# A change to a kernel

A Trainium2 kernel in Tile for eight cores. Each change is traced through the code before it is run; then its result is given, and at the end why.

## The inputs

From the reference program:

~~~python
kernel_name = 'mk_macaron_d1_jaxref_r8_138754'
~~~

The reference program's inputs, by name, type and shape, before any split over the cores:

~~~text
L0_attn_x: bfloat16 [2, 1024, 128]
L0_attn_Wq: bfloat16 [128, 128]
L0_attn_bq: bfloat16 [128]
L0_attn_Wk: bfloat16 [128, 1024]
L0_attn_bk: bfloat16 [1024]
L0_attn_Wv: bfloat16 [128, 1024]
L0_attn_bv: bfloat16 [1024]
L0_attn_Wo: bfloat16 [1024, 128]
L0_attn_bo: bfloat16 [128]
L0_attn_Wc: bfloat16 [8, 64]
L0_ffn_group_centroids: bfloat16 [8, 128]
L0_ffn_expert_centroids: bfloat16 [32, 128]
L0_ffn_bias: bfloat16 [32]
L0_ffn_wg: bfloat16 [32, 128, 256]
L0_ffn_wu: bfloat16 [32, 128, 256]
L0_ffn_wd: bfloat16 [32, 256, 128]
L0_ffn_sg: bfloat16 [128, 256]
L0_ffn_su: bfloat16 [128, 256]
L0_ffn_sd: bfloat16 [256, 128]
~~~

## The kernel

This version passes the check below. Parts that the changes do not touch are left out, as marked.

~~~python
import contextlib
import numpy as np
import concourse.bass as bass
from concourse import mybir
F32 = mybir.dt.float32
BF = mybir.dt.bfloat16
AF = mybir.ActivationFunctionType
OP = mybir.AluOpType
AX = mybir.AxisListType
R8 = ("core_a", "core_b", "hbm")
GROUPS = [list(range(8))]
E, G, H, D = 32, 8, 256, 128
CAP = 320
def input_shard_spec():
    return {
        "L0_attn_x": (None, R8, None),
        "L0_attn_Wq": (None, R8),
        "L0_attn_bq": (R8,),
        "L0_attn_Wk": (None, R8),
        "L0_attn_Wv": (None, R8),
    }
def kernel(tc, ins, outs):
# ... lines 23 to 34 stand in the diff
            for d in dmas:
                tc.add_manual_dep(d.ins, mm.ins.name, mybir.DependencyInfo(
                    mybir.DependencyClass.Sync, mybir.DependencyReason.DATA), reason="pace the weight loads")
        x_bf = cst.tile([128, 2, D], BF, name="x_bf")
        nc.sync.dma_start(out=x_bf[:], in_=ins["L0_attn_x"].rearrange("b p d -> p b d"))
        sgu = cst.tile([128, 2, H], BF, name="sgu")
        wg = cst.tile([128, E, H], BF, name="wg")
        wu = cst.tile([128, E, H], BF, name="wu")
        wd = cst.tile([128, E, 2, D], BF, name="wd")
        sd = cst.tile([128, 2, D], BF, name="sd")
        warm = cst.tile([128, 512], BF, name="warm")
        nc.vector.memset(warm[:], 0.0)
        dum = cst.tile([128, 1], F32, name="dum")
        nc.vector.memset(dum[:], 0.0)
        nc.scalar.activation(out=dum[:], in_=dum[:], func=AF.Silu)
        pwm = psA("pwm")
        for _ in range(18):
            nc.tensor.matmul(pwm[:], lhsT=warm[:, 0:128], rhs=warm[:], start=True, stop=True)
        cent_bf = cst.tile([G + E, D], BF, name="cent_bf")
# ... lines 54 to 57 left out
        bias_bf = cst.tile([128, E], BF, name="bias_bf")
        nc.scalar.dma_start(out=bias_bf[:], in_=ins["L0_ffn_bias"][:].unsqueeze(0).broadcast_to([128, E]))
        def wload(c0, c1):
            a = nc.sync.dma_start(out=wg[:, c0:c1, :], in_=ins["L0_ffn_wg"][c0:c1].rearrange("e d h -> d e h"))
            b = nc.sync.dma_start(out=wu[:, c0:c1, :], in_=ins["L0_ffn_wu"][c0:c1].rearrange("e d h -> d e h"))
            return [a, b]
        def wdload(c0, c1):
            return [nc.sync.dma_start(
                out=wd[:, c0:c1, :, :], in_=ins["L0_ffn_wd"][c0:c1].rearrange("e (p j) d -> p e j d", j=2))]
        wload(0, 2)
        wload(2, 4)
        wload(4, 8)
        wload(8, 12)
        wload(12, 14)
# ... lines 72 to 79 left out
        idb = cst.tile([128, 128], BF, name="idb")
        idf = cst.tile([128, 128], F32, name="idf")
        for t in (idb, idf):
            nc.gpsimd.memset(t[:], 0.0)
            nc.gpsimd.affine_select(out=t[:], in_=t[:], compare_op=OP.not_equal, fill=1.0, base=0,
                                    pattern=[[-1, 128]], channel_multiplier=1)
        cpow = cst.tile([128, 2], F32, name="cpow")
        nc.vector.memset(cpow[:], -0.5)
        ones_bf = cst.tile([128, 128], BF, name="ones_bf")
        nc.vector.memset(ones_bf[:], 1.0)
        ones8 = cst.tile([8, 128], F32, name="ones8")
        nc.vector.memset(ones8[:], 1.0)
        tri = cst.tile([128, 128], BF, name="tri")
        x0 = sb.tile([128, 2, D], F32, name="x0")
        def ln_stats(xt, bs, nm):
# ... lines 95 to 99 left out
            for k, b in enumerate(bs):
                nc.vector.bn_stats(out=s6[:, k, :], in_=xt[:, b, :])
            for k, b in enumerate(bs):
                nc.vector.bn_aggr(out=mv[:, k, :], in_=s6[:, k, :])
            nc.vector.tensor_scalar(out=ve[:], in0=mv[:, :, 1], scalar1=1e-5, scalar2=None, op0=OP.add)
            nc.gpsimd.tensor_tensor(out=rstd[:], in0=ve[:], in1=cpow[:, 0:n], op=OP.pow)
            return mv, rstd
        ch = cst.tile([128, G + E], BF, name="ch")
        cl = cst.tile([128, G + E], BF, name="cl")
        def centroids():
            n = G + E
            c6 = sb.tile([n, 6], F32, name="c6")
            cmv = sb.tile([n, 2], F32, name="cmv")
            cn = sb.tile([n, D], F32, name="cn")
            css = sb.tile([n, 1], F32, name="css")
            crn = sb.tile([n, 1], F32, name="crn")
            nc.vector.bn_stats(out=c6[:], in_=cent_bf[:])
            nc.vector.bn_aggr(out=cmv[:], in_=c6[:])
            nc.vector.scalar_tensor_tensor(out=css[:], in0=cmv[:, 0:1], scalar=cmv[:, 0:1], in1=cmv[:, 1:2], op0=OP.mult, op1=OP.add)
            nc.vector.tensor_scalar(out=css[:], in0=css[:], scalar1=float(D), scalar2=1e-24, op0=OP.mult, op1=OP.max)
            nc.gpsimd.tensor_tensor(out=crn[:], in0=css[:], in1=cpow[0:n, 0:1], op=OP.pow)
            nc.vector.tensor_scalar(out=cn[:], in0=cent_bf[:], scalar1=cmv[:, 0:1], scalar2=crn[:], op0=OP.subtract, op1=OP.mult)
            pc = psA("pc", [128, n])
            nc.tensor.transpose(pc[:], cn[:], idf[0:n, 0:n])
            nc.scalar.copy(out=ch[:], in_=pc[:])
            nc.vector.tensor_tensor(out=cl[:], in0=pc[:], in1=ch[:], op=OP.subtract)
        class Moe:
            def __init__(self, xt, bs, nm, n_early, prior=None, src=None):
                self.xt, self.bs, self.nm, self.n_early, self.prior = xt, bs, nm, n_early, prior
# ... lines 129 to 135 stand in the diff
                nm, n, W, xt = self.nm, self.n, self.W, self.src
                mv, rstd = ln_stats(xt, self.bs, nm)
                raw = xt is x_bf
                dt = BF if raw else F32
                ident = idb if raw else idf
                self.xT = sb.tile([128, W], BF, name="xT" + nm)
                if raw:
                    pr = self.misc("pr" + nm, [128, n, 128], BF)
                    for k, b in enumerate(self.bs):
                        nc.tensor.transpose(pr[:, k, :], xt[:, b, :], idb[:])
                    self.sT = [sb.tile([128, W], BF, name="xr" + nm)]
                    nc.scalar.copy(out=self.sT[0][:], in_=pr[:].rearrange("p k t -> p (k t)"))
                xh = sb.tile([128, n, D], dt, name="xh" + nm)
                for k, b in enumerate(self.bs):
                    nc.vector.tensor_scalar(out=xh[:, k, :], in0=xt[:, b, :], scalar1=mv[:, k, 0:1],
                                            scalar2=rstd[:, k:k + 1], op0=OP.subtract, op1=OP.mult)
                pT = self.misc("pT" + nm, [128, n, 128], dt)
                for k in range(n):
                    nc.tensor.transpose(pT[:, k, :], xh[:, k, :], ident[:])
                pTf = pT[:].rearrange("p k t -> p (k t)")
                nc.scalar.copy(out=self.xT[:], in_=pTf)
                if not raw:
                    xTl = sb.tile([128, W], BF, name="xTl" + nm)
                    nc.vector.tensor_tensor(out=xTl[:], in0=pTf, in1=self.xT[:], op=OP.subtract)
                    self.sT = [self.xT, xTl]
                n2 = sb.tile([128, n], F32, name="n2" + nm)
                self.inv = sb.tile([128, n], F32, name="inv" + nm)
                nc.gpsimd.tensor_tensor(out=n2[:], in0=rstd[:], in1=rstd[:], op=OP.mult)
                nc.gpsimd.tensor_tensor(out=n2[:], in0=n2[:], in1=mv[:, :, 1], op=OP.mult)
                nc.gpsimd.tensor_scalar(out=n2[:], in0=n2[:], scalar1=float(D), scalar2=1e-24, op0=OP.mult, op1=OP.max)
# ... lines 166 to 172 stand in the diff
                    pairs = [(self.sT[0], ch), (self.sT[0], cl)] + [(t, ch) for t in self.sT[1:]]
                    for q, (t, c) in enumerate(pairs):
                        nc.tensor.matmul(psc[:, k, :], lhsT=t[:, k * 128:(k + 1) * 128], rhs=c[:],
                                         start=(q == 0), stop=(q == len(pairs) - 1))
                sc = psc
                t8 = sb.tile([128, n, 8], F32, name="t8" + nm)
                pen = sb.tile([128, n, G], F32, name="pen" + nm)
                bp = sb.tile([128, n, E], F32, name="bp" + nm)
                mk = sb.tile([128, n, E], F32, name="mk" + nm)
                e8 = sb.tile([128, n, 8], F32, name="e8" + nm)
                msk = sb.tile([128, n, E], BF, name="msk" + nm)
                self.msk = msk
                for k in range(n):
                    nc.vector.max(out=t8[:, k, :], in_=sc[:, k, 0:G])
                for k in range(n):
                    nc.vector.tensor_scalar(out=pen[:, k, :], in0=sc[:, k, 0:G], scalar1=t8[:, k, 3:4], scalar2=-1e9,
                                            op0=OP.is_lt, op1=OP.mult)
                for k in range(n):
                    nc.vector.tensor_tensor(
                        out=bp[:, k, :].rearrange("p (g q) -> p g q", q=4),
                        in0=bias_bf[:].rearrange("p (g q) -> p g q", q=4),
                        in1=pen[:, k, :].unsqueeze(2).broadcast_to([128, G, 4]), op=OP.add)
                for k in range(n):
                    nc.vector.scalar_tensor_tensor(out=mk[:, k, :], in0=sc[:, k, G:], scalar=self.inv[:, k:k + 1],
                                                   in1=bp[:, k, :], op0=OP.mult, op1=OP.add)
                for k in range(n):
# ... lines 199 to 204 stand in the diff
                self.cnts = sb.tile([8, n * E], F32, name="cnts" + nm)
                nc.vector.tensor_copy(out=cnt[:], in_=pct[:])
                with tc.collective(replica_groups=GROUPS, shared_outs=[self.cnts[:]], sems=1) as cc:
                    (recv,) = cc.sems
                    inc = cc.remote_dma_broadcast_einops(self.cnts[:], cnt[:], remote_sem=recv, repeat="R p f -> S (R p) f")
                    cc.wait_inc(recv, inc, acquire=[self.cnts[:]])
                nb = sb.tile([128, n], F32, name="nb" + nm)
                nc.vector.tensor_scalar(out=nb[:], in0=e8[:, :, 0], scalar1=-0.5, scalar2=None, op0=OP.mult)
                th = sb.tile([128, n, E], F32, name="th" + nm)
                for k in range(n):
                    nc.scalar.activation(out=th[:, k, :], in_=mk[:, k, :], func=AF.Tanh, scale=0.5, bias=nb[:, k:k + 1])
                fl = lambda t: t[:].rearrange("p k e -> p (k e)")
                om = sb.tile([128, n, E], F32, name="om" + nm)
                ex = sb.tile([128, n, E], F32, name="ex" + nm)
                self.exs = sb.tile([128, n, E], F32, name="exs" + nm)
                den = sb.tile([128, n], F32, name="den" + nm)
                self.rden = sb.tile([128, n], F32, name="rden" + nm)
                nc.vector.tensor_scalar(out=om[:], in0=th[:], scalar1=-1.0, scalar2=1.0, op0=OP.mult, op1=OP.add)
                nc.vector.reciprocal(out=om[:], in_=om[:])
                nc.vector.scalar_tensor_tensor(out=fl(ex), in0=fl(th), scalar=1.0, in1=fl(om), op0=OP.add, op1=OP.mult)
                for k in range(n):
# ... lines 226 to 232 stand in the diff
                    mms = [(tri[:], self.msk[:, k, :]), (rmask[:], self.cnts[:, k * E:(k + 1) * E])]
                    if b == 1:
                        first = self.cnts[:, 0:E] if n == 2 else self.prior.cnts[:, 0:E]
                        mms.append((ones8[:], first))
                    for q, (l, r) in enumerate(mms):
                        nc.tensor.matmul(pos[:, k, :], lhsT=l, rhs=r, start=(q == 0), stop=(q == len(mms) - 1))
                fl = lambda t: t[:].rearrange("p k e -> p (k e)")
                gk = sb.tile([128, n, E], F32, name="gk" + nm)
# ... lines 241 to 246 stand in the diff
                gT = sb.tile([E, W], BF, name="gT" + nm)
                nc.vector.tensor_copy(out=gT[:], in_=pgt[:].rearrange("e k t -> e (k t)"))
# ... lines 249 to 255 stand in the diff
                w = c1 - c0
                m = len(es)
                N = m * 2 * w
                pgt = psA("pg")
                put = psA("pu")
                pg = pgt[:, 0:N].rearrange("p (e j t) -> p e j t", e=m, j=2)
                pu = put[:, 0:N].rearrange("p (e j t) -> p e j t", e=m, j=2)
                gated = es[0] is not None and es[0] >= self.n_early
                xg = None
                if gated:
                    xg = sb.tile([128, m, w], BF, name="xg", bufs=6)
                    e0 = es[0]
                    nc.gpsimd.tensor_tensor(out=xg[:], in0=self.xT[:, c0:c1].unsqueeze(1).broadcast_to([128, m, w]),
                                            in1=self.gb[:, e0:e0 + m, c0:c1], op=OP.mult)
                for k, e in enumerate(es):
                    wv_ = (sgu[:, 0, :] if e is None else wg[:, e, :]).rearrange("p (q j) -> p j q", j=2)
                    for j in range(2):
                        nc.tensor.matmul(pg[:, k, j, :], lhsT=wv_[:, j, :], rhs=self.xT[:, c0:c1], start=True, stop=True)
                for k, e in enumerate(es):
                    wv_ = (sgu[:, 1, :] if e is None else wu[:, e, :]).rearrange("p (q j) -> p j q", j=2)
                    for j in range(2):
                        self.last = nc.tensor.matmul(pu[:, k, j, :], lhsT=wv_[:, j, :], rhs=(xg[:, k, :] if gated else self.xT[:, c0:c1]),
                                         start=True, stop=True)
                s = sb.tile([128, 512], BF, name="s", bufs=4)
                nc.scalar.activation(out=s[:, 0:N], in_=pgt[:, 0:N], func=AF.Silu)
# ... lines 281 to 287 stand in the diff
                    nc.vector.tensor_tensor(out=h[:, 0:N], in0=s[:, 0:N], in1=u[:, 0:N], op=OP.mult)
                else:
                    nc.vector.tensor_tensor(out=h[:, 0:N], in0=s[:, 0:N], in1=put[:, 0:N], op=OP.mult)
                return h[:, 0:N].rearrange("p (e j t) -> p e j t", e=m, j=2), gated or es[0] is None
            def down(self, es, h, gated, c0, c1):
                w = c1 - c0
                m = len(es)
                if not gated:
                    hg = sb.tile([128, m, 2, w], BF, name="hg", bufs=3)
                    for k, e in enumerate(es):
                        nc.vector.tensor_tensor(out=hg[:, k], in0=h[:, k],
                                                in1=self.gb[:, e, c0:c1].unsqueeze(1).broadcast_to([128, 2, w]), op=OP.mult)
                    h = hg
                for k, e in enumerate(es):
                    for j in range(2):
                        wj = sd[:, j, :] if e is None else wd[:, e, j, :]
                        for t in range(w // 128):
                            b = self.bs[c0 // 128 + t]
# ... lines 306 to 352 stand in the diff
        bq = cst.tile([128, 2], BF, name="bq")
        wo = cst.tile([128, 8, D], BF, name="wo")
        bvT = cst.tile([128, 8], BF, name="bvT")
        bo = cst.tile([1, D], BF, name="bo")
        wcbd = cst.tile([128, 128], BF, name="wcbd")
        kw = cst.tile([128, 128], BF, name="kw")
        wqp = cst.tile([128, 2, 128], BF, name="wqp")
        bqp = cst.tile([128, 2], F32, name="bqp")
        kb = cst.tile([128, 1], F32, name="kb")
        bob = cst.tile([128, D], F32, name="bob")
        vsb = cst.tile([128, 16, 2, 65], BF, name="vsb")
        onef = cst.tile([1, 128], F32, name="onef")
        nc.gpsimd.memset(wcbd[:], 0.0)
        nc.gpsimd.memset(bq[:], 0.0)
        def attn_loads(mm):
            def ld(**kw):
                after([nc.sync.dma_start(**kw)], mm)
            with nc.allow_non_contiguous_dma(reason="small weights"):
                ld(out=wk[:], in_=ins["L0_attn_Wk"][:, :])
                ld(out=wv[:], in_=ins["L0_attn_Wv"][:, :])
                ld(out=wq[:], in_=ins["L0_attn_Wq"][:, :])
                ld(out=wo[:], in_=ins["L0_attn_Wo"].rearrange("(r k) d -> k r d", k=128))
                ld(out=bvT[:], in_=ins["L0_attn_bv"].rearrange("(r k) -> k r", k=128))
                ld(out=bo[:], in_=ins["L0_attn_bo"][:].unsqueeze(0))
                for h in range(2):
                    ld(out=wcbd[64 * h:64 * h + 64, 32 * h:32 * h + 8], in_=ins["L0_attn_Wc"].rearrange("d l -> l d"))
                    ld(out=bq[32 * h:32 * h + 8, h:h + 1], in_=ins["L0_attn_bq"][8 * h:8 * h + 8].unsqueeze(1))
        def attn_setup():
# ... lines 381 to 385 left out
                nc.gpsimd.tensor_copy(out=wqp[:, h, 32 * h:32 * h + 8], in_=wq[:, 8 * h:8 * h + 8])
            nc.gpsimd.tensor_copy(out=bqp[:], in_=bq[:])
            pw = psA("pw", [128, 128], BF)
            nc.tensor.transpose(pw[:], wk[:], idb[:])
            wkT = sb.tile([128, 128], BF, name="wkT")
            nc.scalar.copy(out=wkT[:], in_=pw[:])
            pk = psA("pk", [128, 128])
            nc.tensor.matmul(pk[:], lhsT=wkT[:], rhs=wcbd[:], start=True, stop=True)
            nc.scalar.copy(out=kw[:], in_=pk[:])
            pb = psA("pb", [1, 128])
            for r in range(8):
                nc.tensor.matmul(pb[:], lhsT=bvT[:, r:r + 1], rhs=wo[:, r, :], start=(r == 0), stop=(r == 7))
            br = sb.tile([1, 128], F32, name="br")
            nc.vector.tensor_tensor(out=br[:], in0=pb[:], in1=bo[:], op=OP.add)
            pbb = psA("pbb", [128, 128])
            nc.tensor.matmul(pbb[:], lhsT=onef[:], rhs=br[:], start=True, stop=True)
            nc.scalar.copy(out=bob[:], in_=pbb[:])
        hT = [cst.tile([128, 128], BF, name=f"hT{b}") for b in range(2)]
# ... lines 404 to 414 stand in the diff
                (recv,) = cc.sems
                inc = cc.remote_dma_broadcast_einops(hA[b][:], hT[b][:], remote_sem=recv, repeat="R p f -> S p R f")
# ... lines 417 to 447 stand in the diff
        kt = [cst.tile([128, 1024], BF, name=f"kt{b}") for b in range(2)]
        yT = [cst.tile([128, 1024], BF, name=f"yT{b}") for b in range(2)]
        yTr = [cst.tile([128, 8, 128], BF, name=f"yTr{b}") for b in range(2)]
        def proj(b):
            hf = hA[b][:].rearrange("p r t -> p (r t)")
            for c in range(2):
                cs = slice(c * 512, (c + 1) * 512)
                pkk = psA("pkk")
                nc.tensor.matmul(pkk[:], lhsT=kw[:], rhs=hf[:, cs], start=True, stop=True)
                nc.scalar.activation(out=kt[b][:, cs], in_=pkk[:], func=AF.Identity, bias=kb[:])
                for h in range(2):
                    pq = psA("pq")
                    nc.tensor.matmul(pq[:], lhsT=wqp[:, h, :], rhs=hf[:, cs], start=True, stop=True)
                    nc.vector.tensor_scalar(out=qm[b][:, c * 4:c * 4 + 4, h, :], in0=pq[:].rearrange("p (i t) -> p i t", i=4),
                                            scalar1=bqp[:, h:h + 1], scalar2=None, op0=OP.add)
                pv = psA("pv", [128, 4, 2, 64])
                for jj in range(4):
                    j8 = c * 4 + jj
# ... lines 466 to 509 stand in the diff
                inc = cc.remote_dma_broadcast_einops(yTr[b][:], yT[b][:].rearrange("p (s f) -> p s f", s=8), remote_sem=recv,
                                                     rearrange="R p S f -> S p R f")
# ... lines 512 to 570 stand in the diff
~~~

## The check

Each version is built for the chip and then run in the instruction-level simulator with its race detector on. The run must end, and the outputs must be finite and agree with the reference within bounds. A version can fail by a data race, a semaphore race, a deadlock, NaN or inf, wrong values, a read of memory that it has not written, or a refusal by the build. The simulator fills memory that was never written with NaN and refuses most reads of bytes that still belong to an earlier tile. Tile gives a tile its slot at its first write; tiles of one tag take their slots in the order in which the code first writes them, while other ready work may be reordered; a deadlock over slots is found when the kernel is built. The race detector takes semaphore waits and drains, with what follows from them, as order. Queue order serves between TensorE's matmuls and transposes, except in the row-tile case below; on another engine it does not order a compute instruction's write after an earlier compute instruction's read, whatever the distance. It also counts as data races, when nothing orders them, two engines on one PSUM bank and 32-partition quadrant, reads included; two matmuls from different row tiles of one tiling mode into one bank and quadrant; and two Pool instructions in which different Q7 cores both read or both write the same 16 partitions, the cores being counted from each operand's start partition. A wait on an engine's compute instruction covers its earlier compute instructions. Most reads of SBUF or PSUM bytes last written under another tensor's name are refused, padding included.

## Change 1, to the kernel above

~~~diff
--- before.py
+++ after.py
@@ -23,12 +23,31 @@
     nc = tc.nc
     st = contextlib.ExitStack()
     with st:
+        st.enter_context(tc.manual_schedule(engines={mybir.EngineType.PE}))
+        clock = [0.0]
+        chains = []
+        def spawn(gen, delay=0.0):
+            chains.append([clock[0] + delay, gen])
+        def tick(dt):
+            clock[0] += dt
+            due = [c for c in chains if c[0] <= clock[0]]
+            for c in due:
+                lat = next(c[1], None)
+                if lat is None:
+                    chains.remove(c)
+                else:
+                    c[0] = clock[0] + lat
+        def drain(gen=None):
+            while any(gen is None or c[1] is gen for c in chains):
+                tick(0.25)
         cst = st.enter_context(tc.sbuf_pool(name="cst", bufs=1))
         sb = st.enter_context(tc.sbuf_pool(name="sb", bufs=1))
         ps = st.enter_context(tc.psum_pool(name="ps", bufs=1))
         dram = st.enter_context(tc.tile_pool(name="dram", bufs=3, space=bass.MemoryType.DRAM))
         def psA(name, shape=(128, 512), dt=F32):
-            return ps.tile(list(shape), dt, name=name, tag="A", bufs=6)
+            return ps.tile(list(shape), dt, name=name, tag="A", bufs=5)
+        def psM(name, shape, dt=F32):
+            return ps.tile(list(shape), dt, name=name, tag="M", bufs=1)
         def psX(name, shape, dt=F32):
             return ps.tile(list(shape), dt, name=name, tag="X", bufs=2)
         def after(dmas, mm):
@@ -129,7 +148,7 @@
                 self.src = xt if src is None else src
                 self.n = len(bs)
                 self.W = 128 * self.n
-                self.misc = psA if self.n == 2 else psX
+                self.misc = psA if self.n == 2 else psM
                 self.acc = {}
                 self.nacc = {b: 0 for b in bs}
             def norm(self):
@@ -166,7 +185,7 @@
                 nc.gpsimd.tensor_tensor(out=self.inv[:], in0=n2[:], in1=cpow[:, 0:n], op=OP.pow)
                 if raw:
                     nc.gpsimd.tensor_tensor(out=self.inv[:], in0=self.inv[:], in1=rstd[:], op=OP.mult)
-            def route(self):
+            def scores(self):
                 nm, n = self.nm, self.n
                 psc = self.misc("psc" + nm, [128, n, G + E])
                 for k in range(n):
@@ -199,6 +218,9 @@
                     nc.vector.max(out=e8[:, k, :], in_=mk[:, k, :])
                 for k in range(n):
                     nc.vector.tensor_scalar(out=msk[:, k, :], in0=mk[:, k, :], scalar1=e8[:, k, 3:4], scalar2=None, op0=OP.is_ge)
+                self.mk, self.e8 = mk, e8
+            def count(self):
+                nm, n, msk, mk, e8 = self.nm, self.n, self.msk, self.mk, self.e8
                 pct = self.misc("pct" + nm, [1, n * E])
                 nc.tensor.matmul(pct[:], lhsT=ones_bf[:, 0:1], rhs=msk[:].rearrange("p k e -> p (k e)"), start=True, stop=True)
                 cnt = sb.tile([1, n * E], F32, name="cnt" + nm)
@@ -226,7 +248,7 @@
                     nc.vector.scalar_tensor_tensor(out=self.exs[:, k, :], in0=mk[:, k, :], scalar=e8[:, k, 3:4], in1=ex[:, k, :],
                                                    op0=OP.is_ge, op1=OP.mult, accum_out=den[:, k:k + 1])
                 nc.vector.reciprocal(out=self.rden[:], in_=den[:])
-            def gates(self):
+            def position(self):
                 nm, n, W = self.nm, self.n, self.W
                 pos = self.misc("pos" + nm, [128, n, E])
                 for k, b in enumerate(self.bs):
@@ -241,6 +263,9 @@
                 gate = sb.tile([128, n, E], BF, name="gate" + nm)
                 nc.vector.scalar_tensor_tensor(out=fl(gk), in0=fl(pos), scalar=float(CAP), in1=fl(self.exs), op0=OP.is_lt, op1=OP.mult)
                 nc.vector.tensor_tensor(out=gate[:], in0=gk[:], in1=self.rden[:].unsqueeze(2).broadcast_to([128, n, E]), op=OP.mult)
+                self.gate = gate
+            def gates(self):
+                nm, n, W, gate = self.nm, self.n, self.W, self.gate
                 pgt = self.misc("pgt" + nm, [E, n, 128], BF)
                 for k in range(n):
                     nc.tensor.transpose(pgt[:, k, :], gate[:, k, :], idb[:])
@@ -249,7 +274,7 @@
                 gd = dram.tile([E, W], BF, name="gd" + nm)
                 nc.sync.dma_start(out=gd[:], in_=gT[:])
                 self.gb = sb.tile([128, E, W], BF, name="gb" + nm, tag="gb%d" % n, bufs=3 - n)
-                for c, step in ([(16, 4), (20, 4), (0, 8), (24, 8), (8, 8)] if n == 2 else [(16, 16), (0, 16)]):
+                for c, step in ([(20, 4), (0, 8), (24, 8), (8, 8), (16, 4)] if n == 2 else [(16, 16), (0, 16)]):
                     nc.sync.dma_start(out=self.gb[:, c:c + step, :],
                                       in_=gd[c:c + step, :].unsqueeze(0).broadcast_to([128, step, W]))
             def up(self, es, c0, c1, name, evac_u=False):
@@ -281,7 +306,7 @@
                 if es[0] is None or gated:
                     h = sb.tile([128, 512], BF, name="h", bufs=5)
                 else:
-                    h = sb.tile([128, 512], BF, name="hraw", bufs=20)
+                    h = sb.tile([128, 512], BF, name="hraw", bufs=24)
                 if evac_u:
                     u = sb.tile([128, 512], BF, name="u", bufs=4)
                     nc.scalar.copy(out=u[:, 0:N], in_=put[:, 0:N])
@@ -306,47 +331,73 @@
                             if b not in self.acc:
                                 self.acc[b] = psX("acc" + self.nm, [128, 128])
                             n = self.nacc[b]
-                            mm = nc.tensor.matmul(self.acc[b][:], lhsT=wj, rhs=h[:, k, j, t * 128:(t + 1) * 128],
+                            mm = nc.tensor.matmul(self.acc[b][:], lhsT=h[:, k, j, t * 128:(t + 1) * 128], rhs=wj,
                                              start=(n == 0), stop=(n == 2 * (E + 1) - 1))
                             self.nacc[b] += 1
                             self.last = mm
             def finish(self, b, xo):
-                accs = sb.tile([128, 128], F32, name="accs", bufs=2)
-                nc.scalar.copy(out=accs[:], in_=self.acc[b][:])
-                po = psX("po", [128, 128])
-                nc.tensor.transpose(po[:], accs[:], idf[:])
-                nc.vector.scalar_tensor_tensor(out=xo[:, b, :], in0=po[:], scalar=0.5, in1=self.xt[:, b, :], op0=OP.mult, op1=OP.add)
+                nc.vector.scalar_tensor_tensor(out=xo, in0=self.acc[b][:], scalar=0.5, in1=self.xt[:, b, :], op0=OP.mult, op1=OP.add)
+            def chain(self):
+                self.norm()
+                yield 0.9
+                self.scores()
+                yield 2.2
+                self.count()
+                yield 3.0
+                self.position()
+                yield 1.0
+                self.gates()
         x1 = sb.tile([128, 2, D], F32, name="x1")
-        A = Moe(x0, [0, 1], "a", n_early=16, src=x_bf)
-        A.norm()
-        nc.gpsimd.tensor_copy(out=x0[:], in_=x_bf[:])
-        centroids()
-        nc.gpsimd.affine_select(out=tri[:], in_=ones_bf[:], compare_op=OP.is_gt, fill=0.0, base=0,
-                                pattern=[[1, 128]], channel_multiplier=-1)
-        A.route()
+        NA = 20
+        A = Moe(x0, [0, 1], "a", n_early=NA, src=x_bf)
+        def start():
+            centroids()
+            A.norm()
+            nc.gpsimd.tensor_copy(out=x0[:], in_=x_bf[:])
+            nc.gpsimd.affine_select(out=tri[:], in_=ones_bf[:], compare_op=OP.is_gt, fill=0.0, base=0,
+                                    pattern=[[1, 128]], channel_multiplier=-1)
+            A.scores()
+            yield 1.6
+            A.count()
+            yield 3.0
+            A.position()
+            yield 1.0
+            A.gates()
+        LOADS_E = {
+            1: lambda: wload(14, 18),
+            4: lambda: wload(18, 20) + wdload(0, 4),
+            7: lambda: wdload(20, 24) + wload(20, 22),
+            10: lambda: wload(22, 24),
+            13: lambda: wdload(4, 8),
+            16: lambda: wload(24, 26) + wdload(8, 12),
+        }
+        LOADS_Q = {
+            0: lambda: wdload(24, 28) + wload(26, 28),
+            1: lambda: wdload(12, 20) + wload(28, 32),
+            2: lambda: wdload(28, 32),
+        }
         pend = []
         def flush(M, lag, c0, c1):
             while len(pend) > lag:
                 es, hh, gt = pend.pop(0)
                 M.down(es, hh, gt, c0, c1)
+                tick(0.26)
+        spawn(start())
+        tick(0)
         hs, gt = A.up([None], 0, 256, "hs")
-        A.down([None], hs, gt, 0, 256)
+        tick(0.5)
         early = [[], []]
-        for e in range(16):
+        hsd = (hs, gt)
+        for e in range(NA):
             hh, gt = A.up([e], 0, 256, "hr", evac_u=(e % 4 == 1))
             for b in range(2):
                 early[b].append(([e], hh[:, :, :, b * 128:(b + 1) * 128], gt))
+            tick(0.53)
             if e == 1:
-                after(wload(14, 18), A.last)
-            if e == 4:
-                A.gates()
-                after(wload(18, 20) + wdload(0, 4), A.last)
-            if e == 7:
-                after(wdload(16, 20) + wload(20, 22), A.last)
-            if e == 10:
-                after(wload(22, 24), A.last)
-            if e == 13:
-                after(wdload(20, 24) + wdload(4, 8), A.last)
+                A.down([None], *hsd, 0, 256)
+                tick(0.26)
+            if e in LOADS_E:
+                after(LOADS_E[e](), A.last)
         wk = cst.tile([128, 128], BF, name="wk")
         wv = cst.tile([128, 128], BF, name="wv")
         wq = cst.tile([128, 16], BF, name="wq")
@@ -404,11 +455,13 @@
         hA = [cst.tile([128, 8, 128], BF, name=f"hA{b}") for b in range(2)]
         x1b = sb.tile([128, 2, D], F32, name="x1b")
         def gather_h(b):
+            A.finish(b, x1[:, b, :])
             mv, rstd = ln_stats(x1, [b], f"h{b}")
             xh = sb.tile([128, D], BF, name="xhb", bufs=2)
             nc.vector.tensor_scalar(out=xh[:], in0=x1[:, b, :], scalar1=mv[:, 0, 0:1],
                                     scalar2=rstd[:, 0:1], op0=OP.subtract, op1=OP.mult)
-            pT = psX("pTb", [128, 128], BF)
+            yield 2.8
+            pT = psM("pTb", [128, 128], BF)
             nc.tensor.transpose(pT[:], xh[:], idb[:])
             nc.vector.tensor_copy(out=hT[b][:], in_=pT[:])
             with tc.collective(replica_groups=GROUPS, shared_outs=[hA[b][:]], sems=1) as cc:
@@ -417,31 +470,30 @@
                 cc.wait_inc(recv, inc, acquire=[hA[b][:]])
         for b in range(2):
             c0, c1 = b * 128, (b + 1) * 128
-            for e in range(16, E, 2):
-                hh, gt = A.up([e, e + 1], c0, c1, "hl", evac_u=(e % 4 == 2))
+            nu = (E - NA) // 2
+            for q in range(nu):
+                e = NA + 2 * q
+                hh, gt = A.up([e, e + 1], c0, c1, "hl", evac_u=(q % 2 == 1))
                 pend.append(([e, e + 1], hh, gt))
-                if b == 0:
-                    if e == 16:
-                        after(wload(24, 28), A.last)
-                    if e == 18:
-                        after(wdload(24, 28) + wdload(8, 12), A.last)
-                    if e == 20:
-                        after(wload(28, 32), A.last)
-                    if e == 22:
-                        after(wdload(28, 32) + wdload(12, 16), A.last)
-                    if e == 26:
-                        attn_loads(A.last)
-                if b == 1 and e == 24:
+                tick(0.53)
+                if b == 0 and q in LOADS_Q:
+                    after(LOADS_Q[q](), A.last)
+                if b == 0 and q == 4:
+                    attn_loads(A.last)
+                want = NA - (q * NA) // nu if q else NA
+                while len(early[b]) > want:
+                    A.down(*early[b].pop(0), c0, c1)
+                    tick(0.13)
+                flush(A, 2, c0, c1)
+                if b == 1 and q == 2:
                     attn_setup()
-                if e >= 18:
-                    for _ in range(2):
-                        A.down(*early[b].pop(0), c0, c1)
-                flush(A, 2, c0, c1)
-            flush(A, 0, c0, c1)
             while early[b]:
                 A.down(*early[b].pop(0), c0, c1)
-            A.finish(b, x1)
-            gather_h(b)
+                tick(0.13)
+            flush(A, 0, c0, c1)
+            gb_chain = gather_h(b)
+            spawn(gb_chain)
+            tick(0)
         for b in range(2):
             nc.gpsimd.tensor_tensor(out=x1b[:, b, :], in0=x1[:, b, :], in1=bob[:], op=OP.add)
         qm = [cst.tile([128, 8, 2, 128], BF, name=f"qm{b}") for b in range(2)]
@@ -466,44 +518,59 @@
                     nc.tensor.matmul(pv[:, jj, :, :].rearrange("p h l -> p (h l)"), lhsT=hf[:, j8 * 128:(j8 + 1) * 128],
                                      rhs=wv[:], start=True, stop=True)
                 nc.vector.tensor_copy(out=vsb[:, b * 8 + c * 4:b * 8 + c * 4 + 4, :, 0:64], in_=pv[:])
-        def attend(b, mid=None):
+        def attend(b):
             blocks = [(i, j) for i in range(8) for j in range(i + 1)]
             where = {}
             todo = list(range(8))
+            late = []
+            due = []
             def finish(i):
-                py = psX("py", [128, 2, 65])
+                pyx = psX("py", [128, 512])
+                py = pyx[:, 0:130].rearrange("p (h c) -> p h c", h=2)
                 for h in range(2):
                     for j in range(i + 1):
                         pt, q = where[i, j]
                         nc.tensor.matmul(py[:, h, :], lhsT=pt[:, q, h, :], rhs=vsb[:, b * 8 + j, h, :],
                                          start=(j == 0), stop=(j == i))
+                    tick(0.045 * (i + 1))
                 rs = sb.tile([128, 2], F32, name="rs", bufs=3)
                 nc.vector.reciprocal(out=rs[:], in_=py[:, :, 64])
                 ys = sb.tile([128, 2, 64], BF, name="ys", bufs=3)
                 nc.vector.tensor_tensor(out=ys[:], in0=py[:, :, 0:64], in1=rs[:].unsqueeze(2).broadcast_to([128, 2, 64]), op=OP.mult)
-                pyt = psX("pyt", [128, 128], BF)
-                nc.tensor.transpose(pyt[:], ys[:].rearrange("p h l -> p (h l)"), idb[:])
-                nc.vector.tensor_copy(out=yT[b][:, i * 128:(i + 1) * 128], in_=pyt[:])
+                late.append((i, pyx, ys))
+            def turn():
+                i, pyx, ys = late.pop(0)
+                pyt = pyx[:, 256:320].bitcast(BF)
+                nc.tensor.transpose(pyt, ys[:].rearrange("p h l -> p (h l)"), idb[:])
+                nc.vector.tensor_copy(out=yT[b][:, i * 128:(i + 1) * 128], in_=pyt)
             nch = len(blocks) // 2
-            for c in range(nch + 4):
-                if c < nch:
-                    blk = blocks[c * 2:(c + 1) * 2]
-                    pS = psA("pS", [128, 2, 256])
-                    pt = sb.tile([128, 2, 2, 128], BF, name="pt", bufs=16)
-                    for q, (i, j) in enumerate(blk):
-                        where[i, j] = (pt, q)
-                        nc.tensor.matmul(pS[:, q, :], lhsT=kt[b][:, j * 128:(j + 1) * 128],
-                                         rhs=qm[b][:, i, :, :].rearrange("p h t -> p (h t)"), start=True, stop=True)
-                    nc.scalar.activation(out=pt[:].rearrange("p n h t -> p n (h t)"), in_=pS[:], func=AF.Exp, scale=0.125)
-                    for q, (i, j) in enumerate(blk):
-                        if i == j:
-                            nc.gpsimd.affine_select(out=pt[:, q, :, :], in_=pt[:, q, :, :], compare_op=OP.is_ge, fill=0.0,
-                                                    base=0, pattern=[[0, 2], [1, 128]], channel_multiplier=-1)
-                if mid is not None and c == 8:
-                    mid()
-                done = (c - 2) * 2
-                while todo and (todo[0] + 1) * (todo[0] + 2) // 2 <= done:
+            for c in range(nch):
+                blk = blocks[c * 2:(c + 1) * 2]
+                pS = psA("pS", [128, 2, 256])
+                pt = sb.tile([128, 2, 2, 128], BF, name="pt", bufs=16)
+                for q, (i, j) in enumerate(blk):
+                    where[i, j] = (pt, q)
+                    nc.tensor.matmul(pS[:, q, :], lhsT=kt[b][:, j * 128:(j + 1) * 128],
+                                     rhs=qm[b][:, i, :, :].rearrange("p h t -> p (h t)"), start=True, stop=True)
+                nc.scalar.activation(out=pt[:].rearrange("p n h t -> p n (h t)"), in_=pS[:], func=AF.Exp, scale=0.125)
+                for q, (i, j) in enumerate(blk):
+                    if i == j:
+                        nc.gpsimd.affine_select(out=pt[:, q, :, :], in_=pt[:, q, :, :], compare_op=OP.is_ge, fill=0.0,
+                                                base=0, pattern=[[0, 2], [1, 128]], channel_multiplier=-1)
+                tick(0.26)
+                done = (c - 3) * 2
+                if late and due[0] <= c:
+                    due.pop(0)
+                    turn()
+                while todo and (todo[0] + 1) * (todo[0] + 2) // 2 <= done and len(late) < 2:
                     finish(todo.pop(0))
+                    due.append(c + 2)
+            while todo or late:
+                if todo and len(late) < 2:
+                    finish(todo.pop(0))
+                    if todo:
+                        continue
+                turn()
         def exchange_y(b):
             with tc.collective(replica_groups=GROUPS, shared_outs=[yTr[b][:]], sems=1) as cc:
                 (recv,) = cc.sems
@@ -512,59 +579,72 @@
                 cc.wait_inc(recv, inc, acquire=[yTr[b][:]])
         x2 = sb.tile([128, 2, D], F32, name="x2")
         def out_proj(b):
-            pa = psX("pao", [128, 128])
+            pa = psM("pao", [128, 128])
             for r in range(8):
                 nc.tensor.matmul(pa[:], lhsT=yTr[b][:, r, :], rhs=wo[:, r, :], start=(r == 0), stop=(r == 7))
             nc.vector.tensor_tensor(out=x2[:, b, :], in0=pa[:], in1=x1b[:, b, :], op=OP.add)
+        x3 = sb.tile([128, 2, D], BF, name="x3")
+        xall = [cst.tile([128, 8, 128], BF, name=f"xall{b}") for b in range(2)]
+        NE = [16, 16]
+        C = [Moe(x2, [0], "c", n_early=NE[0])]
+        C.append(Moe(x2, [1], "d", n_early=NE[1], prior=C[0]))
+        def prep(b):
+            exchange_y(b)
+            yield 2.6
+            out_proj(b)
+            yield 2.8
+            yield from C[b].chain()
+        def second():
+            yield 3.0
+            proj(1)
+        drain(None)
         proj(0)
-        attend(0, mid=lambda: proj(1))
-        exchange_y(0)
-        NE0, NE1 = 16, 16
-        C0 = Moe(x2, [0], "c", n_early=NE0)
-        C1 = Moe(x2, [1], "d", n_early=NE1, prior=C0)
-        out_proj(0)
-        C0.norm()
-        C0.route()
-        C0.gates()
+        spawn(second())
+        attend(0)
+        drain(None)
+        prep0 = prep(0)
+        spawn(prep0)
+        tick(0)
         attend(1)
-        exchange_y(1)
-        x3 = sb.tile([128, 2, D], F32, name="x3")
-        xall = [cst.tile([128, 8, 128], BF, name=f"xall{b}") for b in range(2)]
+        prep1 = prep(1)
+        spawn(prep1)
+        tick(0)
         def emit_out(b):
-            xb = sb.tile([128, 128], BF, name=f"xb{b}")
-            nc.vector.tensor_copy(out=xb[:], in_=x3[:, b, :])
             with tc.collective(replica_groups=GROUPS, shared_outs=[xall[b][:]], sems=1) as cc:
                 (recv,) = cc.sems
-                inc = cc.remote_dma_broadcast_einops(xall[b][:], xb[:], remote_sem=recv, repeat="R p f -> S p R f")
+                inc = cc.remote_dma_broadcast_einops(xall[b][:], x3[:, b, :], remote_sem=recv, repeat="R p f -> S p R f")
                 cc.wait_inc(recv, inc, acquire=[xall[b][:]])
             nc.sync.dma_start(out=outs[0][b].rearrange("(r p) d -> p r d", r=8), in_=xall[b][:])
-        def run(M, b, between=None):
-            hs, gt = M.up([None], 0, 128, "hs")
-            M.down([None], hs, gt, 0, 128)
+        def run(M, b, own):
+            while not hasattr(M, "xT"):
+                tick(0.25)
+            hsd = M.up([None], 0, 128, "hs")
+            tick(0.3)
             early = []
             for e in range(0, M.n_early, 2):
-                hh, gt = M.up([e, e + 1], 0, 128, "hr")
+                hh, gt = M.up([e, e + 1], 0, 128, "hr", evac_u=(e % 8 == 2))
                 early.append(([e, e + 1], hh, gt))
-                if between is not None and e == 4:
-                    between()
-                    between = None
-            for e in range(M.n_early, E, 2):
-                hh, gt = M.up([e, e + 1], 0, 128, "hl")
+                tick(0.53)
+                if e == 2:
+                    M.down([None], *hsd, 0, 128)
+                    tick(0.13)
+            drain(own)
+            nu = (E - M.n_early) // 2
+            ne = len(early)
+            for q in range(nu):
+                e = M.n_early + 2 * q
+                hh, gt = M.up([e, e + 1], 0, 128, "hl", evac_u=(q % 2 == 1))
                 pend.append(([e, e + 1], hh, gt))
-                if early:
-                    es_, h_, g_ = early.pop(0)
-                    M.down(es_, h_, g_, 0, 128)
+                tick(0.53)
+                while len(early) > ne - (q * ne) // nu:
+                    M.down(*early.pop(0), 0, 128)
+                    tick(0.26)
                 flush(M, 2, 0, 128)
+            while early:
+                M.down(*early.pop(0), 0, 128)
+                tick(0.26)
             flush(M, 0, 0, 128)
-            while early:
-                es_, h_, g_ = early.pop(0)
-                M.down(es_, h_, g_, 0, 128)
-            M.finish(b, x3)
+            M.finish(b, x3[:, b, :])
             emit_out(b)
-        def prep1():
-            out_proj(1)
-            C1.norm()
-            C1.route()
-            C1.gates()
-        run(C0, 0, between=prep1)
-        run(C1, 1)
+        run(C[0], 0, prep0)
+        run(C[1], 1, prep1)
~~~

### Trace

1. The diff, hunk by hunk.
 - Head: `manual_schedule` on PE, `clock`/`chains`/`spawn`/`tick`/`drain`; tag A goes from 6 to 5 banks, new tag M has 1, X keeps 2.
 - `Moe`: one-block `misc` becomes `psM`; `route` splits into `scores`/`count`, `gates` into `position`/`gates`; the gb DMA order changes; `hraw` goes from 20 to 24.
 - `down`: operands swapped; `finish` loses `accs` and the transpose `po`; `chain` is added.
 - Stage A: `NA = 20`, generator `start`, load tables, shared down moved to e == 1.
 - `gather_h` becomes a generator with `pTb` in M; the late loop is rebuilt on q.
 - `attend`: `py` and `pyt` share one X tile; new `late`/`due` queue.
 - Tail: `prep`, `second`, `drain`; `x3` becomes BF and `xb` goes; `run` is rebuilt.

2. Space. PSUM is 5 + 1 + 2 = 8 banks, the number the Trainium skill gives per partition. Every M tile fits one bank: `pao` is 512 bytes, `psc` 40 fp32. In SBUF, `hraw` adds 4 × 1024 bytes; `accs` (2 × 512), both `xb` (2 × 256) and half of `x3` (512) leave. Net growth is 2 KiB, and the total cannot be formed with lines left out.

3. Does the swapped matmul still compute the block? `lhsT=h[:, k, j, t * 128:(t + 1) * 128], rhs=wj` contracts over 128 hidden partitions and yields [token, D]. The old form gave [D, token] and transposed it. `finish` now adds `self.xt[:, b, :]`, which is [token, D], so removing the transpose matches. Only acc is a PSUM input there. Count for A per block: shared 2, early 20 × 2, late 12 × 2, total 66 = 2 × 33, so `stop` falls on the last. For C: 2 + 32 + 32 = 66. acc[0] and acc[1] sit in two X banks, so neither `start` clears the other.

4. Are names moved across the split still defined? `count` unpacks `self.msk, self.mk, self.e8`, set in `scores`. `position` reads `self.exs`, `self.rden`, `self.cnts`, set in `count`. `gates` reads `self.gate`, set in `position`. `sc` is used only within `scores`. These close.

5. Does A's chain emit every write before its reader? `spawn(start())` then `tick(0)` runs `centroids`, `norm` and `scores`, so `xT`, `ch` and `cl` exist before `A.up([None], ...)`. Clock: 0.5, 1.03 after e = 0, 1.56 after e = 1, then 1.82 after the shared down, where `count` runs. `position` follows at about 4.9 and `gates` at about 6. The e loop ends at about 11.4, so `self.gb` is written in code before q = 0, the first gated up. The shared down at e == 1 takes the branch without gb because `gt` is true for None. The gb pieces 20–24, 0–8, 24–32, 8–16, 16–20 cover all 32 experts.

6. Could a weight be read before its load is emitted? wg/wu: 0–14 first, 14–18 at e 1, 18–20 at e 4, 20–22 at e 7, 22–24 at e 10, 24–26 at e 16, 26–28 at q 0, 28–32 at q 1. Expert 26 is first used at q 3, 28 at q 4. wd: 0–4, 20–24, 4–8, 8–12 in the e loop; 24–28 at q 0, 12–20 at q 1, 28–32 at q 2. Block 0 with nu = 6: q 1 wants 17 left and pops 0–2; q 2 wants 14 and pops 3–5, flushing [20, 21]; q 3 pops 6–9; q 4 wants 7 and pops 10–12, flushing [24, 25]; q 5 pops 13–15; the tail pops 16–19 and flushes the pairs from 28. Every load precedes its down. `after` ties each load to a matmul already emitted, and later matmuls depend on it, so no cycle forms.

7. Slots with PE held in code order. `hraw`: 20 live through block 1, then 8 per C, against 24. `h`: `pend` keeps 2 after a flush, so 3 are live against 5; the shared one ends at e 1. `hg` is written and consumed in down order. In A each tile but `pwm`, which nothing reads, is evacuated by ScalarE or VectorE work that needs no later PE instruction. X holds acc[0] and acc[1] until `A.finish`, and no other X tile is written before `attend`. `accs`/`po` no longer ask for an X slot.

8. Can M with one slot deadlock when prep(0) and prep(1) interleave? Each of `pTb`, `pao`, `pT`, `psc`, `pct`, `pos`, `pgt` is written and fully read between two yields; no M tile is kept across a yield. The next M writer waits for readers that depend on earlier instructions only. `tick` is also called inside `finish(i)` of `attend`, yet the chains touch A and M there, never X. No step in a chain calls `tick`, so no generator is re-entered. This closes.

9. `attend`, c by c. c = 4: done = 2, finish(0), due 6. c = 5: done = 4, finish(1), due 7, `late` holds 2. c = 6: turn 0, done = 6, finish(2). c = 7: turn 1. c = 8: turn 2, done = 10, finish(3). c = 17: done = 28, finish(6). The closing loop does finish(7) when fewer than 2 are late, then turns. At most 2 X tiles are live. `pt` has 18 tiles in 16 slots: chunk 16 needs pt 0, last read by finish(1) at c 5; chunk 17 needs pt 1, last read by finish(2) at c 6. Both precede it on PE.

10. Does `pyt` in the `py` bank collide or lose sums? `pyx[:, 256:320].bitcast(BF)` is 128 bf16 at byte 1024, while `py` ends at byte 520. Both head groups have stopped before `turn`. The Trainium skill states that a 2-byte transpose clears the bank's bits and overwrites; no later accumulation uses the tile. The transpose reads `ys`, whose producer is the last VectorE read of `py`, so the PE write is ordered after that read. The copy then waits for the transpose. The output is unit-step, even and word-aligned, which the Trainium skill requires for each element to land at its own address.

11. `gather_h`: `A.finish(b, x1[:, b, :])` runs on `tick(0)`, so both `x1` halves are written before the `x1b` adds; `bob` comes from `attn_setup` at b 1, q 2, after `attn_loads` at b 0, q 4. `drain(None)` makes sure that both gathers have been emitted before `proj(0)`. `second` puts `proj(1)` inside attend(0), and the drain after it guarantees emission before attend(1).

12. Tail. attend(1) ticks 18 × 0.26 + 36 × 0.045 × 2, about 7.9; prep(0) needs 12.5 plus rounding. `run` spins until `xT` exists, then `drain(own)` guarantees `gates` before any down using gb. The shared down at e 2 needs no gate. C[1] `position` reads `self.prior.cnts`; prep(0) is ahead by a whole attend with the same latencies, so `C[0].count` is emitted earlier. Downs: nu = ne = 8, one pair per q from 1, the rest after. `pend` is empty between runs.

13. Output. `x3` in BF receives the single rounding that `xb` used to make; each `x3[:, b, :]` is written by `finish` before its broadcast, and the halves are disjoint. Collectives are emitted by the same deterministic clock on all cores, so their order agrees.

14. Weighing: no step left a fault. The riskiest new access is the transpose into the live `py` bank, closed by its dependence on `ys`; next is the single M bank, closed by every reader standing before the yield. What remains is how the builder treats the fixed PE order and the bitcast view, which the printed lines do not contradict. The forecast is a pass.

Verdict before the run: it passes the check (chance of passing: 85 in 100).

### Result

The version passed the check.

## Why change 1 passed

A near version deadlocked:

~~~text
concourse.bass_interp.DeadlockException: Deadlock detected!
Tile pao_1426 (needed by I-1427, InstMatmult from kernel.py::584) is waiting for a slot of tag 'X' of pool 'ps' (bufs=2); all of that tag's slots are held by py_1389, py_1401.
If the tiles on a line above must be live at the same time, raise bufs= for their tag or give some of them another tag.
Core 0, ins I-1428, InstMatmult from kernel.py::584 deadlocked waiting for instruction I-1427, InstMatmult from kernel.py::584 to start in instruction I-1428
Core 0, ins I-1429, InstMatmult from kernel.py::584 deadlocked waiting for instruction I-1428, InstMatmult from kernel.py::584 to start in instruction I-1429
[cut]
~~~

From that version to this one:

~~~diff
--- before.py
+++ after.py
@@ -524,5 +524,5 @@
             todo = list(range(8))
             late = []
-            late_c = [-9]
+            due = []
             def finish(i):
                 pyx = psX("py", [128, 512])
@@ -560,10 +560,10 @@
                 tick(0.26)
                 done = (c - 3) * 2
-                if late and c >= late[0][0] and late_c[0] <= c - 3:
+                if late and due[0] <= c:
+                    due.pop(0)
                     turn()
                 while todo and (todo[0] + 1) * (todo[0] + 2) // 2 <= done and len(late) < 2:
                     finish(todo.pop(0))
-                    late_c.append(c)
-                    late_c.pop(0) if len(late_c) > 1 else None
+                    due.append(c + 2)
             while todo or late:
                 if todo and len(late) < 2:
@@ -580,5 +580,5 @@
         x2 = sb.tile([128, 2, D], F32, name="x2")
         def out_proj(b):
-            pa = psX("pao", [128, 128])
+            pa = psM("pao", [128, 128])
             for r in range(8):
                 nc.tensor.matmul(pa[:], lhsT=yTr[b][:, r, :], rhs=wo[:, r, :], start=(r == 0), stop=(r == 7))
~~~

The riskiest point is a helper chain that runs inside `tick` while `attend` holds both X banks. `late` lets two `py` tiles stay live, and a bank is freed only after the later transpose in `turn()` and its copy. PE is under `manual_schedule`, so an instruction already placed ahead of that transpose cannot be passed by it.

Hand count for `attend(1)`: `out_proj(0)` falls due 2.6 after `spawn(prep0)`. The ticks reach 2.36 after `finish(2)` and 2.62 at c = 7, so its matmuls are emitted there, before `turn()` for row 1, with the tiles of rows 1 and 2 both live. `pa = psM("pao", [128, 128])` keeps this safe: M has one bank, and `pao` is read by VectorE before the next yield, needing no later PE instruction.

The near version had `psX` on that line. Its message names `pao_1426` waiting for tag 'X' with both slots held by `py_1389, py_1401`: the same cycle, there with rows 0 and 1 live, since its older test for `turn()` is first met at c = 8, where the tick to 2.61 has already emitted `out_proj(0)`. The new `due` test alone would not remove it, because the count above still finds two live `py` tiles; the tag of `pao` does. The rule is that a tile waiting for a slot needs releases that do not stand behind it in the fixed PE order; it comes from the code and the message. Because Tile found it while building, nothing would have reached a chip.

The trace in hindsight. The forecast was right. Step 8 decided it: chains run inside `attend` "touch A and M there, never X", and every M tile is read before a yield, which is the point where the near version failed. Step 9 supplied the limit of two live X tiles. One false number: step 5 puts `position` "at about 4.9". `count` runs at 1.82, so `position` is due at 4.82, and the ticks reach 4.47 at e = 6 and 5.00 at e = 7; it runs at 5.00. Nothing depends on it. Step 7 also has `accs` asking for an X slot; `accs` was an SBUF tile of `sb`, and only `po` used X, which changes nothing in the verdict. Step 2 could not form the SBUF total because of left-out lines; the pass settles that it fits, and that the builder accepts the bitcast view and the fixed PE order.

To carry over. When one engine's order is fixed and helper chains are emitted inside another loop, find each tile a chain opens, and check that its tag is not fully held by tiles whose release stands later in that engine's order.
